# A change to a kernel

A Trainium2 kernel in raw Bass. Each change is traced through the code before it is run; then its result is given, and at the end why.

## The inputs

From the reference program:

~~~python
kernel_name = 'mk_conv_preact_d1_conv_nchw128_r4_7ad01b'
~~~

The reference program's inputs, by name, type and shape:

~~~text
x: float32 [32, 32, 110, 110]
L0_conv_conv_w: float32 [1, 32, 7, 7]
L0_conv_conv_b: float32 [1]
L0_conv_bn_g: float32 [1]
L0_conv_bn_b: float32 [1]
L0_conv_bn_m: float32 [1]
L0_conv_bn_v: float32 [1]
L0_conv_w_qkv: float32 [96, 32]
L0_conv_b_qkv: float32 [96]
L0_conv_w_o: float32 [32, 32]
L0_conv_b_o: float32 [32]
L0_conv_ln1_g: float32 [32]
L0_conv_ln1_b: float32 [32]
L0_conv_w1: float32 [64, 32]
L0_conv_b1: float32 [64]
L0_conv_w2: float32 [32, 64]
L0_conv_b2: float32 [32]
L0_conv_ln2_g: float32 [32]
L0_conv_ln2_b: float32 [32]
~~~

## The kernel

This version passes the check below. Parts that the changes do not touch are left out, as marked.

~~~python
import concourse.bass as bass
from concourse import mybir
from contextlib import ExitStack
def preact_conv_token_attention(
    nc, x, conv_w, conv_b, bn_g, bn_b, bn_m, bn_v, w_qkvT, b_qkv, w_oT, b_o, ln1_g, ln1_b,
    w1T, b1, w2T, b2, ln2_g, ln2_b, pos, const, out,
):
    f32, bf16, fp16, u32 = mybir.dt.float32, mybir.dt.bfloat16, mybir.dt.float16, mybir.dt.uint32
    ALU, ACT, AX = mybir.AluOpType, mybir.ActivationFunctionType, mybir.AxisListType.X
    B, C, H, _ = x.shape
    HW = H * H
    NB = 128 // C
    G = B // NB
    NH, HD = 8, C // 8
    K, HALF = 192, 96
    KS, DIL = 7, 5
    U = 30
    RQ, BLKS, BW = 30, 6, 5 * H
    XI, RT, RING = 4, 6, 40
    IW = RQ * H
    OUT_T, CUT = 11, (3 * H, 2 * H)
    FCH, FL = 32, 379
    PADDED = FCH * FL
    CW, CBLK = 5 * (H + 15), 7 * (55 * (H + 15) + 5)
    BASE, TALL = (0, 8, 15, 23), (8, 7, 8, 7)
    EPS = 1e-5
    SIGN_STEPS, EXACT_STEPS = 24, 2
    TOPK_STEPS = SIGN_STEPS + EXACT_STEPS
    table = [nc.dram_tensor(f"table{n}", [112 * NB * RQ * 4, C], f32).ap() for n in range(G)]
# ... lines 30 to 36 stand in the diff
        def sb(name, shape, dt=f32):
            return ctx.enter_context(nc.sbuf_tensor(name, shape, dt))
        def pb(name, shape, dt=f32):
            return ctx.enter_context(nc.psum_tensor(name, shape, dt))
        counted = {}
        def raised(name, per=1, step=1):
            s = ctx.enter_context(nc.semaphore(name))
            counted[s.name] = per, step
            return s
        def upto(s, g, k=None):
            per, step = counted[s.name]
            return step * (per * g + (per if k is None else k + 1))
        NCONST = const.shape[1]
        cst = sb("cst", [128, NCONST])
        at = [0]
        def take(p, n):
            v = cst[0:p, at[0]:at[0] + n]
            at[0] += n
            return v
        ident = take(128, 128)
        ones = take(128, 128)
        tri = take(H, H)
        blk = take(128, 128)
        head_pick = take(128, 8)
        iota_k = take(H, K)
        slot_col = take(HALF, 2)
        row_cols = take(H, 2)
        first_chunk = take(128, NB)
        tab_base = take(HALF, 8)
        imp_base = take(HALF, 8)
        bones_f = take(128, 128)
        bones = sb("bones", [128, 128], bf16)
        ident_b = sb("ident_b", [HALF, HALF], bf16)
        sel = sb("sel", [128, 8, HALF], bf16)
        zrow = sb("zrow", [H, H])
        w_conv = sb("w_conv", [128, 8, KS * OUT_T])
# ... lines 73 to 91 left out
        mom = sb("mom", [128, G * NB, 6])
# ... lines 93 to 112 left out
        hot_a = eq_cg[:].rearrange("p a b j -> p (a b j)")[:, 0:NB * K].rearrange("p (b k) -> p b k", k=K)
        hot = sb("hot", [H, NB, K], bf16)
# ... lines 115 to 123 left out
        tok_t = sb("tok_t", [128, K])
        qk_f = sb("qk_f", [128, 2, K])
        qk_p = sb("qk_p", [128, 2, 3, K], bf16)
        QR = sb("QR", [128, 2, 4 * NB, K], bf16)
        KR = sb("KR", [128, 4 * NB, K], bf16)
# ... lines 129 to 131 left out
        least_t = sb("least_t", [128, 2, K], bf16)
        pt = sb("pt", [HALF, 2, 2, NH // 2, K])
        o_t = sb("o_t", [128, K])
        rden = sb("rden", [HALF, NH])
        o_tok = sb("o_tok", [HALF, 2, NB, C])
        act_t = sb("act_t", [128, K])
        hid = sb("hid", [128, 2, K])
# ... lines 139 to 148 left out
        pp = pb("pp", [128, 512])
# ... lines 150 to 161 left out
        var_ok = raised("var_ok", NB)
        rstd_ok = raised("rstd_ok", NB)
        xn_ok = raised("xn_ok", 3 * NB)
        conv_ok = raised("conv_ok", 16)
        cv_cp = raised("cv_cp", 16)
        cv_w = [raised(f"cv_w{i}", NB, 16) for i in range(2)]
        y7_in = [raised(f"y7_in{b}", 1, 32) for b in range(NB)]
        y_ok = raised("y_ok", NB)
        gelu_ok = raised("gelu_ok")
        imp_ok = raised("imp_ok", 2)
        imp_w = raised("imp_w", 1, 16)
        flat_in = raised("flat_in", 1, 16)
        imp_in = raised("imp_in", 1, 16)
        th_ok = raised("th_ok", TOPK_STEPS)
        cnt_ok = raised("cnt_ok", TOPK_STEPS)
        cnt_sum = raised("cnt_sum", TOPK_STEPS)
        small_rd = raised("small_rd", TOPK_STEPS + 2)
        tsel_ok = raised("tsel_ok")
        tb_ok = raised("tb_ok")
        tot_ok = raised("tot_ok")
        off_ok = raised("off_ok")
        hot_ok = raised("hot_ok")
        pick_ok = raised("pick_ok")
        im_ok = raised("im_ok")
        part_ok = raised("part_ok")
        parts_w = raised("parts_w", 1, 16)
        idx_ok = raised("idx_ok")
        tok_in = raised("tok_in", 1, 24 * 16)
        diag_ok = raised("diag_ok")
        rep_ok = raised("rep_ok")
        tok_ok = raised("tok_ok")
        tokt_ok = raised("tokt_ok")
        tokt_cp = raised("tokt_cp")
        qkv_ok = raised("qkv_ok")
        qk_cp = raised("qk_cp", 2)
# ... lines 197 to 203 stand in the diff
        lt_tr = raised("lt_tr", NB)
        lt_cp = raised("lt_cp", NB)
        st_ok = raised("st_ok", 32)
        e_ok = raised("e_ok", 32)
        pv_ok = raised("pv_ok", 8)
        ot_cp = raised("ot_cp", 8)
        ot_tr = raised("ot_tr", 8)
        o_ok = raised("o_ok", 8)
        oa_tr = raised("oa_tr")
        oa_cp = raised("oa_cp")
        wo_ok = raised("wo_ok")
        v1_ok = raised("v1_ok")
        r1_ok = raised("r1_ok")
        t1_ok = raised("t1_ok")
        t1_tr = raised("t1_tr")
        t1_cp = raised("t1_cp")
        h_ok = raised("h_ok")
        h_cp = raised("h_cp")
        ff_ok = raised("ff_ok")
        v2_ok = raised("v2_ok")
        r2_ok = raised("r2_ok")
        t2_ok = raised("t2_ok")
        scat = raised("scat", 1, 8 * 16)
        rt_in = [raised(f"rt_in{i}", 1, 16) for i in range(RT)]
        ib_in = [raised(f"ib_in{i}", 2, 48) for i in range(2)]
        pad_w = raised("pad_w", 1, 64)
        rt_tr = raised("rt_tr", U)
        ib_ok = raised("ib_ok", U)
        wgt_ok = raised("wgt_ok", U)
        res_ok = raised("res_ok", U)
        fin_ok = raised("fin_ok", U)
        out_w = [raised(f"out_w{i}", 1, 64) for i in range(4)]
        own = {e: ctx.enter_context(nc.semaphore(f"own_{e}")) for e in ("dve", "act", "pool")}
        block = ctx.enter_context(nc.Block())
        LOAD, INTO, MOMENTS, NORMAL = -21, -11, -5, (-3, -2, -1)
# ... lines 239 to 245 stand in the diff
        TWO_BANKS = next(g for g in range(G + 1) if U * g + BACK > U * (G - 1) + INTO + U - 1)
        def back_bank(g, u):
            return xb if g >= TWO_BANKS and u % 2 else tr
        def at(slot, first, n=1):
            g, k = (slot - first) // U, (slot - first) % U
            return [(g, k)] if k < n and 0 <= g < G else []
        def images(slot, first, n=1):
            return [(g, b, slot - first - U * g - BASE[b]) for g in range(G) for b in range(NB)
                    if 0 <= slot - first - U * g - BASE[b] < n]
        score_at, turned_at, value_at, least_at, column_at = {}, {}, {}, {}, {}
        for b in range(NB):
            for d in range(4):
                score_at[5 * b + d] = 8 * b + 2 * d, 8 * b + 2 * d + 1
                turned_at[5 * b + 5 + d] = 8 * b + 2 * d, 8 * b + 2 * d + 1
                value_at[5 * b + 7 + d] = 2 * b + d // 2, d % 2
            least_at[5 * b + 3] = b
            column_at[5 * b + 4] = b
        rounds = [[] for _ in range(U)]
        round_end = {}
        for b in range(NB):
            for r in range(4):
                slot = BASE[b] + 2 * r
                if 2 * r + 1 < TALL[b]:
                    rounds[slot].append((4 * b + r, 0, 2))
                    rounds[slot + 1].append((4 * b + r, 2, 4))
                    round_end[slot + 1] = 4 * b + r
                else:
                    rounds[slot].append((4 * b + r, 0, 2))
                    rounds[slot].append((4 * b + r, 2, 4))
                    round_end[slot] = 4 * b + r
        def spans(u):
            parts = []
            for r in range(4 * u, 4 * u + 4):
                if parts and parts[-1][0] == r // RQ:
                    parts[-1][2] += H
# ... lines 281 to 295 left out
        def _(sp):
# ... lines 297 to 306 left out
            for b in range(NB):
                q = slice(C * b, C * b + C)
                for n, w in enumerate((wq, wk, wv)):
# ... lines 310 to 317 left out
            for n, v in enumerate((b_qkv[2 * C:3 * C], b_o, ln1_g, ln1_b, b2, ln2_g, ln2_b)):
                load(rep[:, n], v.rearrange("(o p c) -> o p c", o=1, p=1).broadcast_to([HALF, NB, C]))
            for n, v in enumerate((conv_b, bn_g, bn_b, bn_m, bn_v)):
                load(bn[:, n:n + 1], v.rearrange("(o c) -> o c", o=1).broadcast_to([H, 1]))
            sp.dma_start(parts_dram[:, :, :, H:120, :].rearrange("g q b i j -> (g q b) (i j)"),
                         y7[0:G * 3 * NB].rearrange("p b k j -> p (b k j)").bitcast(bf16)[:, 0:10 * H]).then_inc(pad_w, 16)
# ... lines 324 to 354 left out
                    sp.dma_start(dst, res[C * s:C * s + C, 10 * H * (n % 4):10 * H * (n % 4) + dst.shape[1] * BW
                                          ].rearrange("p (q r) -> p q r", r=BW)).then_inc(out_w[n % 4], 16)
            def round_out(g, r):
                b, q = r // 4, r // 2 % 2
                sp.wait_ge(cv_cp, upto(cv_cp, g, r))
                if g:
                    sp.wait_ge(y7_in[b], upto(y7_in[b], g - 1))
                sp.dma_start(conv_rows[2 * b + q, 0:KS * OUT_T * CW].rearrange("(p x) -> p x", x=CW), cvr[:, q, :]
                             ).then_inc(cv_w[q], 16)
            def taps_in(g, b):
                for q in range(2):
                    sp.wait_ge(cv_w[q], upto(cv_w[q], g, b))
                if g:
                    sp.wait_ge(y_ok, upto(y_ok, g - 1, b))
                else:
                    sp.wait_ge(pad_w, upto(pad_w, 0))
                for q in range(2):
                    taps = conv_rows[2 * b + q].rearrange("(k x) -> k x", k=KS)[:, 0:55 * (H + 15)]
                    sp.dma_start(y7[55 * q:55 * q + 55, b], taps.rearrange("k (p r) -> p k r", r=H + 15)[:, :, 0:H]
                                 ).then_inc(y7_in[b], 16)
            def imp_out(g):
                sp.wait_ge(imp_ok, upto(imp_ok, g))
                if g >= 2:
                    sp.wait_ge(tok_in, upto(tok_in, g - 2))
                    sp.wait_ge(imp_in, upto(imp_in, g - 2))
                sp.dma_start(imp_rows[g % 2], ge[:]).then_inc(imp_w, 16)
            def flat_load(g):
                sp.wait_ge(imp_w, upto(imp_w, g))
                sp.wait_ge(pad_w, upto(pad_w, 0))
                if g:
                    sp.wait_ge(cnt_ok, upto(cnt_ok, g - 1))
                sp.dma_start(flat[:], imp_flat[g % 2].rearrange("(p f) o -> p (f o)", f=FL)).then_inc(flat_in, 16)
            def imp_load(g):
                if g:
                    sp.wait_ge(im_ok, upto(im_ok, g - 1))
# ... lines 390 to 409 stand in the diff
                             parts[:].rearrange("p q b j -> p (q b) j")).then_inc(parts_w, 16)
            for s in SLOTS:
                for g, b, n in images(s, LOAD, 8):
                    if n % 2 == 0 and NB * g + b >= XI:
                        load_x(sp, NB * g + b, n // 2)
                for b in range(NB):
                    for g, n in at(s, IMPB[b]):
                        imp_parts_in(g, b)
                for g, n in at(s, BACK - 2, 2):
                    for u in range(4 * n, min(4 * n + 4, RT)):
                        back_in(g, u)
                for g, n in at(s, BACK + 1, U - RT):
                    back_in(g, n + RT)
                for g, n in at(s, INTO, U):
                    table_out(g, n)
                for g, n in at(s, 1, U):
                    if n in round_end and round_end[n] % 2:
                        round_out(g, round_end[n])
                for b in range(NB):
                    for g, n in at(s, TAPS[b]):
                        taps_in(g, b)
                for g, n in at(s, BACK + 1, U):
                    for o in range(12):
                        if (10 * o + 9) // 4 == n:
                            out_store(g, o)
                for g, n in at(s, IMP_OUT):
                    imp_out(g)
                for g, n in at(s, FLAT):
                    flat_load(g)
                for g, n in at(s, IMP_IN):
                    imp_load(g)
                for g, n in at(s, EMBED + 5):
                    rows_out(g)
                for g, n in at(s, EMBED + 7):
                    rows_back(g)
                for g, n in at(s, PARTS_OUT):
                    parts_out(g)
            for n in range(4):
                sp.wait_ge(out_w[n], upto(out_w[n], 3 * G - 1))
        NL = loads[0]
        @block.tensor
        def _(pe):
# ... lines 452 to 486 left out
            sc_read, pp_read, ms_read = ([], []), [], []
            def count(g, k):
                for value in backed[-1:]:
                    pe.wait_ge(res_ok, value)
# ... lines 491 to 493 left out
            def unit_back(g, u):
                n = U * g + u
                bank = back_bank(g, u)
                if bank is tr:
                    for value in backed[-1:]:
                        pe.wait_ge(res_ok, value)
                    for value in searched[-1:]:
                        pe.wait_ge(small_rd, value)
                    backed.append(upto(res_ok, g, u))
                else:
                    pe.wait_ge(xt_cp, upto(xt_cp, G - 1))
                    for value in backed_xb[-1:]:
                        pe.wait_ge(res_ok, value)
# ... lines 507 to 514 left out
                        pe.wait_ge(ib_in[b % 2], upto(ib_in[b % 2], g, b // 2))
                if u:
                    pe.wait_ge(wgt_ok, upto(wgt_ok, g, u - 1))
                elif g:
                    pe.wait_ge(wgt_ok, upto(wgt_ok, g - 1))
                at0 = 4 * H * u % (2 * IW)
                mm(ib[:, 0:4 * H], bones[:], imp_b[:, at0:at0 + 4 * H], start=True, stop=True).then_inc(ib_ok, 1)
            def thresholds(g):
                for value in backed[-1:]:
                    pe.wait_ge(res_ok, value)
                searched.append(upto(small_rd, g, TOPK_STEPS))
                pe.wait_ge(tsel_ok, upto(tsel_ok, g))
                mm(tr[0:H, THR:THR + NB], ones[:, 0:H], tsel[:], start=True, stop=True).then_inc(tb_ok, 1)
            def offsets(g):
                for value in backed[-1:]:
                    pe.wait_ge(res_ok, value)
                searched.append(upto(small_rd, g))
                pe.wait_ge(tot_ok, upto(tot_ok, g))
                mm(tr[0:H, OFFS:OFFS + 8], tri, tot[:], start=True, stop=True)
                mm(tr[0:H, TOTS:TOTS + 8], ones[0:H, 0:H], tot[:], start=True, stop=True).then_inc(off_ok, 1)
            def pick(g):
                pe.wait_ge(hot_ok, upto(hot_ok, g))
                for p in range(2):
                    for sem, value in sc_read[p][-1:]:
                        pe.wait_ge(sem, value)
                    sc_read[p].append((idx_ok, upto(idx_ok, g)))
                for half in range(2):
                    for b in range(NB):
                        last = mm(sc[0:HALF, half, 112 * b:112 * b + 112], hot[:, b, HALF * half:HALF * half + HALF],
                                  cs[:, b, :], start=True, stop=True)
                last.then_inc(pick_ok, 1)
            def moments_spread(g):
                pe.wait_ge(diag_ok, upto(diag_ok, g))
                for sem, value in pp_read[-1:]:
                    pe.wait_ge(sem, value)
                pp_read.append((tok_ok, upto(tok_ok, g)))
                mm(pp[0:HALF, 0:256], ones[0:C, 0:HALF], diag[:], start=True, stop=True).then_inc(rep_ok, 1)
            def tokens_turn(g):
                pe.wait_ge(tok_ok, upto(tok_ok, g))
                pp_read.append((tokt_cp, upto(tokt_cp, g)))
                for half in range(2):
                    last = nc.tensor.transpose(pp[:, HALF * half:HALF * half + HALF],
                                               tok2[g % 2][:, NB * half:NB * half + NB, :].rearrange("p b c -> p (b c)"), ident[0:HALF, 0:HALF])
                last.then_inc(tokt_ok, 1)
            def project(g):
                pe.wait_ge(tokt_cp, upto(tokt_cp, g))
                for p in range(2):
                    for sem, value in sc_read[p][-1:]:
                        pe.wait_ge(sem, value)
                    sc_read[p].append((qk_cp, upto(qk_cp, g, p)))
                pp_read.append((v_cp, upto(v_cp, g)))
                mm(sc[:, 0, 0:K], wq[:], tok_t[:], start=True, stop=True)
                mm(sc[:, 1, 0:K], wk[:], tok_t[:], start=True, stop=True)
                for half in range(2):
                    last = mm(pp[0:HALF, 128 * half:128 * half + 128], tok_t[:, HALF * half:HALF * half + HALF], wv[:],
                              start=True, stop=True)
                last.then_inc(qkv_ok, 1)
            def scores(g, j):
                b, hh, e, half = j // 8, (j // 4) % 2, (j // 2) % 2, j % 2
                if j == 0:
                    pe.wait_ge(rows_in, upto(rows_in, g))
                for sem, value in sc_read[0][-1:]:
                    pe.wait_ge(sem, value)
                sc_read[0].append((least_ok, upto(least_ok, g, j)))
                for n in range(2):
                    x = 4 * b + 2 * hh + n
                    last = mm(sc[0:HALF, 0, K * n:K * n + K], QR[:, e, x, HALF * half:HALF * half + HALF], KR[:, x, :],
                              start=True, stop=True)
                last.then_inc(s_ok, 1)
            def least_turn(g, b):
                pe.wait_ge(lp_ok, upto(lp_ok, g, b))
                for sem, value in sc_read[0][-1:]:
                    pe.wait_ge(sem, value)
                sc_read[0].append((lt_cp, upto(lt_cp, g, b)))
                for half in range(2):
                    last = mm(sc[:, 0, HALF * half:HALF * half + HALF],
                              least_p[:, 2 * half:2 * half + 2].rearrange("p e x -> p (e x)"), ident_b[:], start=True, stop=True)
                last.then_inc(lt_tr, 1)
            def turned(g, j):
                b, hh, e, kh = j // 8, (j // 4) % 2, (j // 2) % 2, j % 2
                bank = pp if kh else sc[:, 1]
                read = pp_read if kh else sc_read[1]
                if j % 8 == 0:
                    pe.wait_ge(lt_cp, upto(lt_cp, g, b))
                for sem, value in read[-1:]:
                    pe.wait_ge(sem, value)
                read.append((e_ok, upto(e_ok, g, j)))
                for n in range(2):
                    x = 4 * b + 2 * hh + n
                    mm(bank[0:HALF, K * n:K * n + K], KR[:, x, HALF * kh:HALF * kh + HALF], QR[:, e, x, :],
                       start=True, stop=False)
                    last = mm(bank[0:HALF, K * n:K * n + K], sel[:, 4 * e + 2 * hh + n, :], least_t[:, b % 2, :], start=False, stop=True)
                last.then_inc(st_ok, 1)
            def values(g, unit):
# ... lines 609 to 611 left out
                for sem, value in ms_read[-1:]:
                    pe.wait_ge(sem, value)
                ms_read.append((o_ok, upto(o_ok, g, unit)))
                pe.wait_ge(e_ok, upto(e_ok, g, 4 * unit + 3))
                for kh in range(2):
                    for q in range(4):
                        last = mm(ms[32 * q:32 * q + 32, 0:K], vpad[:, kh, NH * b + 4 * hh + q:NH * b + 4 * hh + q + 4, :].rearrange("p h d -> p (h d)"), pt[:, unit % 2, kh, q, :],
                                  start=kh == 0, stop=kh == 1, skip_group_check=True)
                last.then_inc(pv_ok, 1)
# ... lines 621 to 626 left out
            def mix(g):
                pe.wait_ge(o_ok, upto(o_ok, g))
                for sem, value in ms_read[-1:]:
                    pe.wait_ge(sem, value)
# ... lines 631 to 641 left out
            def feed(g):
                pe.wait_ge(t1_ok, upto(t1_ok, g))
                for sem, value in ms_read[-1:]:
                    pe.wait_ge(sem, value)
# ... lines 646 to 649 left out
            def feed_in(g):
                pe.wait_ge(t1_cp, upto(t1_cp, g))
                for sem, value in sc_read[1][-1:]:
                    pe.wait_ge(sem, value)
                sc_read[1].append((h_cp, upto(h_cp, g)))
                for pair in range(2):
                    last = mm(sc[:, 1, K * pair:K * pair + K], w1[:, pair, :], act_t[:], start=True, stop=True)
# ... lines 657 to 666 left out
            for s in SLOTS:
                if s == 0:
                    pe.wait_ge(dve_set, upto(dve_set, 0, 1))
                if s == EMBED:
# ... lines 671 to 673 left out
                for g, n in at(s, SCORES, U):
                    if n in turned_at:
                        turned(g, turned_at[n][0])
                for g, n in at(s, SCORES, U):
                    if n in score_at:
                        scores(g, score_at[n][0])
                for g, n in at(s, BACK, U):
                    unit_back(g, n)
                for g, n in at(s, SCORES, U):
# ... lines 683 to 686 left out
                for g, n in at(s, 0, U):
                    for part in rounds[n][0:1]:
                        conv_part(g, part[0], part[1], part[2])
                for g, n in at(s, BACK - 1, U):
                    spread(g, n)
                for g, n in at(s, SCORES, U):
                    if n in score_at:
                        scores(g, score_at[n][1])
# ... lines 695 to 706 left out
                for g, n in at(s, EMBED + 1):
                    moments_spread(g)
                for g, n in at(s, EMBED + 2):
                    tokens_turn(g)
                for g, n in at(s, EMBED + 3):
# ... lines 712 to 714 left out
                for g, n in at(s, 0, U):
                    for part in rounds[n][1:2]:
                        conv_part(g, part[0], part[1], part[2])
                for g, n in at(s, SCORES, U):
# ... lines 719 to 725 left out
        def _(act):
# ... lines 727 to 746 left out
            def round_copy(g, r):
# ... lines 748 to 751 left out
                rows = cvr[:, q, :].rearrange("p (r j) -> p r j", j=H + 15)[:, 3 * half:5 if half else 3, 15:H + 15]
                nc.scalar.copy(rows, cv[0:KS * OUT_T, 0:CUT[half]].rearrange("p (r j) -> p r j", j=H)).then_inc(cv_cp, 1)
# ... lines 754 to 767 left out
            def embed(g):
                act.wait_ge(tokt_ok, upto(tokt_ok, g))
                nc.scalar.copy(tok_t[:], pp[:, 0:K]).then_inc(tokt_cp, 1)
            def project(g):
# ... lines 772 to 774 left out
                A(qk_f[:, 0], sc[:, 0, 0:K], ACT.Identity, scale=-HD ** -0.5, bias=qk_bias[:, 0:1]).then_inc(qk_cp, 1)
                A(qk_f[:, 1], sc[:, 1, 0:K], ACT.Identity, bias=qk_bias[:, 1:2]).then_inc(qk_cp, 1)
            def least_turn(g, b):
# ... lines 778 to 782 left out
                nc.scalar.copy(least_t[:, b % 2, :], sc[:, 0, 0:K]).then_inc(lt_cp, 1)
            def exps(g, j):
                unit, e, kh = j // 4, (j // 2) % 2, j % 2
                act.wait_ge(st_ok, upto(st_ok, g, j))
                if j % 4 == 0 and unit >= 2:
                    act.wait_ge(pv_ok, upto(pv_ok, g, unit - 2))
                elif j % 4 == 0 and g:
                    act.wait_ge(pv_ok, upto(pv_ok, g - 1))
                bank = pp if kh else sc[:, 1]
                A(pt[:, unit % 2, kh, e:4:2, :], bank[0:HALF, 0:2 * K].rearrange("p (h q) -> p h q", q=K), ACT.Exp,
                  scale=-1.0).then_inc(e_ok, 1)
            def values(g, unit):
                act.wait_ge(pv_ok, upto(pv_ok, g, unit))
# ... lines 796 to 799 left out
                nc.scalar.copy(o_t[:], ms[:, 0:K]).then_inc(ot_cp, 1)
            def mix(g):
                act.wait_ge(oa_tr, upto(oa_tr, g))
                nc.scalar.copy(act_t[:], ms[:, 256:256 + K]).then_inc(oa_cp, 1)
            def feed(g):
                act.wait_ge(t1_tr, upto(t1_tr, g))
                nc.scalar.copy(act_t[:], ms[:, 256:256 + K]).then_inc(t1_cp, 1)
            def feed_in(g):
                act.wait_ge(h_ok, upto(h_ok, g))
                A(hid[:].rearrange("p a q -> p (a q)"), sc[:, 1, 0:2 * K], ACT.Relu, bias=b1_col[:]).then_inc(h_cp, 1)
# ... lines 810 to 812 left out
            for s in SLOTS:
# ... lines 814 to 818 left out
                for g, n in at(s, SCORES, U):
# ... lines 820 to 829 left out
                for g, n in at(s, SCORES, U):
# ... lines 831 to 841 left out
                for g, n in at(s, EMBED + 2):
                    embed(g)
                for g, n in at(s, EMBED + 3):
# ... lines 845 to 848 left out
        def _(pool):
# ... lines 850 to 855 left out
            def normalise(g, b, part):
                m = NB * g + b
                if part == 0:
# ... lines 859 to 861 left out
                lo, hi = 10 * part, 10 * part + 10
# ... lines 863 to 889 left out
            def split_qk(g):
                pool.wait_ge(qk_cp, upto(qk_cp, g))
                if g:
                    pool.wait_ge(rows_w, upto(rows_w, g - 1))
                link(gp.tensor_copy(qk_p[:, :, 0, :], qk_f[:]))
                link(gp.tensor_tensor(qk_f[:], qk_f[:], qk_p[:, :, 0, :], ALU.subtract))
                link(gp.tensor_copy(qk_p[:, :, 1, :], qk_f[:]))
                gp.tensor_tensor(qk_p[:, :, 2, :], qk_f[:], qk_p[:, :, 1, :], ALU.subtract).then_inc(split_ok, 1)
# ... lines 898 to 915 left out
            def scatter(g, part):
                pool.wait_ge(t2_ok, upto(t2_ok, g))
                for k in range(2 * part, 2 * part + 2):
# ... lines 919 to 921 left out
            for s in SLOTS:
# ... lines 923 to 925 left out
                for g, n in at(s, SCORES, U):
# ... lines 927 to 936 left out
                for g, n in at(s, EMBED + 4):
# ... lines 938 to 946 left out
                for part in range(3):
                    for g, b, n in images(s, NORMAL[part]):
                        normalise(g, b, part)
        @block.vector
        def _(dve):
# ... lines 952 to 987 left out
            def refine(g, k):
                dve.wait_ge(cnt_sum, upto(cnt_sum, g, k))
                step = 2.0 ** -(k + 1)
                v.tensor_scalar(th[:, 1:2], tr[:, COUNT + k:COUNT + k + 1], 2 * K - ALL - 0.5, -step, ALU.is_ge, ALU.mult
# ... lines 992 to 1002 left out
            def settle(g, k):
                dve.wait_ge(cnt_sum, upto(cnt_sum, g, k))
                step = 2.0 ** -k
                v.tensor_scalar(th[:, 1:2], tr[:, COUNT + k:COUNT + k + 1], K - 0.5, step, ALU.is_ge, ALU.mult).then_inc(small_rd, 1)
# ... lines 1007 to 1029 left out
            def find_ranks(g):
                dve.wait_ge(off_ok, upto(off_ok, g))
                post(v.tensor_copy(off[:, 0:8], tr[0:H, OFFS:OFFS + 8]))
                v.tensor_scalar(off[:, 8:12], tr[0:H, TOTS:TOTS + 4], -1.0, float(K), ALU.mult, ALU.add).then_inc(small_rd, 1)
# ... lines 1034 to 1059 left out
            def find_index(g, half):
# ... lines 1061 to 1069 left out
                for half in range(2):
                    ks = slice(NB * half, NB * half + NB)
                    rows = sc[0:HALF, half, 0:448].rearrange("p (b j) -> p b j", j=112)[:, :, 110]
                    offs = sc[0:HALF, half, 0:448].rearrange("p (b j) -> p b j", j=112)[:, :, 111]
                    post(v.scalar_tensor_tensor(pixf[:, 2, ks], rows, float(H), col[:, ks], op0=ALU.mult, op1=ALU.add))
# ... lines 1075 to 1078 left out
                sync()
                if g >= 2:
                    dve.wait_ge(scat, upto(scat, g - 2))
                v.tensor_copy(idx[:, g % 2], pixf[:]).then_inc(idx_ok, 1)
            def importance_sum(g, b):
                dve.wait_ge(y7_in[b], upto(y7_in[b], g))
                v.reduce_sum(yy[:, b], y7[:, b].rearrange("p k j -> p j k"), AX).then_inc(y_ok, 1)
            def importance(g, n):
                if n == 0:
                    dve.wait_ge(gelu_ok, upto(gelu_ok, g))
                b = slice(2 * n, 2 * n + 2)
                link(v.tensor_scalar(yy[:, b], ge[:, b], 1.0, None, ALU.add))
                v.reciprocal(ge[:, b], yy[:, b]).then_inc(imp_ok, 1)
            def diagonals(g):
                eye = ident[0:C, 0:C].unsqueeze(1).to_broadcast([C, NB, C])
                for half, kind in enumerate((0, 2)):
                    last = v.tensor_tensor(diag[:, 128 * half:128 * half + 128].rearrange("p (b c) -> p b c", c=C), eye,
                                           mom[0:C, NB * g:NB * g + NB, kind].unsqueeze(2).to_broadcast([C, NB, C]), ALU.mult)
                    if half == 0:
                        post(last)
                last.then_inc(diag_ok, 1)
            def embed(g):
                dve.wait_ge(tok_in, upto(tok_in, g))
                dve.wait_ge(rep_ok, upto(rep_ok, g))
                tok = tok2[g % 2]
                m = pp[0:HALF, 0:128].rearrange("p (b c) -> p b c", c=C)
                r = pp[0:HALF, 128:256].rearrange("p (b c) -> p b c", c=C)
                for half in range(2):
                    ks = slice(NB * half, NB * half + NB)
                    post(v.tensor_tensor(tok[:, ks], tok_x[:, g % 2, ks], m, ALU.subtract))
                sync()
                for half in range(2):
                    ks = slice(NB * half, NB * half + NB)
                    post(v.tensor_tensor(tok[:, ks], tok[:, ks], r, ALU.mult))
                sync()
                link(v.tensor_tensor(tok[:], tok[:], tok_imp[:].unsqueeze(2).to_broadcast([HALF, 8, C]), ALU.mult))
                v.tensor_tensor(tok[:], tok[:], tok_pos[:], ALU.add).then_inc(tok_ok, 1)
            def value_rows(g):
                dve.wait_ge(qkv_ok, upto(qkv_ok, g))
                for half in range(2):
                    last = v.tensor_tensor(vpad[:, half, 0:NB * NH, 0:HD],
                                           pp[0:HALF, 128 * half:128 * half + 128].rearrange("p (h d) -> p h d", d=HD),
                                           rep[:, 0].rearrange("p b (h d) -> p (b h) d", d=HD), ALU.add)
                    if half == 0:
                        post(last)
                last.then_inc(v_cp, 1)
            def least_of(g, j):
                b, hh, e, half = j // 8, (j // 4) % 2, (j // 2) % 2, j % 2
                dve.wait_ge(s_ok, upto(s_ok, g, j))
                if j % 8 == 0 and b >= 2:
                    dve.wait_ge(lp_ok, upto(lp_ok, g, b - 2))
                elif j % 8 == 0 and g:
                    dve.wait_ge(lp_ok, upto(lp_ok, g - 1, b + 2))
                v.tensor_reduce(least[:, b % 2, 2 * half + e, 2 * hh:2 * hh + 2],
                                sc[0:HALF, 0, 0:2 * K].rearrange("p (h q) -> p h q", q=K), AX, ALU.min).then_inc(least_ok, 1)
            def values(g, unit):
                b, hh = unit // 2, unit % 2
                dve.wait_ge(ot_tr, upto(ot_tr, g, unit))
                o = ms[0:HALF, 256:512].rearrange("p (h d) -> p h d", d=32)
                link(v.reciprocal(rden[:], o[:, :, HD]))
                for half in range(2):
                    h = slice(4 * half, 4 * half + 4)
                    last = v.tensor_tensor(o_tok[:, half, b, 16 * hh:16 * hh + 16].rearrange("p (h d) -> p h d", d=HD), o[:, h, 0:HD],
                                           rden[:, h].unsqueeze(2).to_broadcast([HALF, 4, HD]), ALU.mult)
                    if half == 0:
                        post(last)
                last.then_inc(o_ok, 1)
            halves = slice(0, NB), slice(NB, 2 * NB)
            def norm_first(y, bias, res_in, out_v):
                for half in range(2):
                    post(v.tensor_tensor(out_v[:, halves[half]], y[:, halves[half]], rep[:, bias], ALU.add))
                sync()
                link(v.tensor_tensor(out_v[:], out_v[:], res_in[:], ALU.add))
                link(v.reduce_sum(rs[:, 0, :], out_v[:], AX))
                link(v.tensor_scalar(rs[:, 0, :], rs[:, 0, :], 1.0 / C, None, ALU.mult))
                link(v.tensor_tensor(out_v[:], out_v[:], rs[:, 0, :].unsqueeze(2).to_broadcast([HALF, 8, C]), ALU.subtract))
                link(v.tensor_tensor(sq[:], out_v[:], out_v[:], ALU.mult))
                link(v.reduce_sum(rs[:, 3, :], sq[:], AX))
                return v.tensor_scalar(rs[:, 1, :], rs[:, 3, :], 1.0 / C, EPS, ALU.mult, ALU.add)
            def norm_last(gain, shift, out_v):
                link(v.tensor_tensor(out_v[:], out_v[:], rs[:, 2, :].unsqueeze(2).to_broadcast([HALF, 8, C]), ALU.mult))
# ... lines 1160 to 1179 left out
            for w in (ms, QR, KR, imp_b, least_p, w_conv, wq, wk, wv, wo, w1, w2, y7, vpad, zrow, xt, mom, cvr, rs):
# ... lines 1181 to 1183 left out
            sync()
            v.memset(X[64:128, :, 5 * BW:IW], 0.0).then_inc(x_pad, 1)
            v.memset(vpad[:, :, 0:NB * NH, HD:HD + 1], 1.0).then_inc(dve_set, 1)
            for n in range(8):
                piece(0, n)
            moments(0)
            dve.wait_ge(cst_in, upto(cst_in, 0))
            dve.wait_ge(w_in, upto(w_in, 0))
            for z in range(8):
                for s in range(4):
                    low = 4 * (z // 4 * 2 + z % 4) + s - OUT_T * (z // 4) - 3
                    t0, t1 = max(0, low), min(OUT_T - 1, low + KS - 1)
                    if t0 <= t1 and 4 * (z // 4 * 2 + z % 4) + s < 2 * OUT_T:
                        q = slice(C * s, C * s + C)
                        taps = w_conv[q, z].rearrange("p (k t) -> p k t", t=OUT_T)
                        post(v.tensor_copy(taps[:, :, t0:t1 + 1], w_small[q, :, t0 - low:t1 - low + 1]))
            for b in range(NB):
                post(v.tensor_copy(cs[:, b, 110:112], row_cols))
            sync()
            post(v.tensor_copy(ident_b[:], ident[0:HALF, 0:HALF]))
            for n in range(8):
                post(v.tensor_copy(sel[:, n, :], head_pick[:, n:n + 1].to_broadcast([128, HALF])))
            sync()
            v.tensor_copy(bones[:], bones_f).then_inc(dve_set, 1)
            for s in SLOTS:
                if s == 26:
                    dve.wait_ge(ready, 16 * NL)
                    link(v.tensor_scalar(bn[:, 7:8], bn[:, 4:5], EPS, None, ALU.add))
                    v.tensor_tensor(bn[:, 6:7], bn[:, 0:1], bn[:, 3:4], ALU.subtract).then_inc(dve_set, 1)
                if s == 29:
                    dve.wait_ge(bn_rstd, upto(bn_rstd, 0))
                    dve.wait_ge(dve_set, upto(dve_set, 0, 2))
                    link(v.tensor_tensor(bn[:, 5:6], bn[:, 1:2], bn[:, 7:8], ALU.mult))
                    link(v.tensor_scalar(bn[:, 6:7], bn[:, 6:7], bn[:, 5:6], bn[:, 2:3], ALU.mult, ALU.add))
                for g, n in at(s, SEARCH):
# ... lines 1219 to 1229 stand in the diff
                    settle(g, SIGN_STEPS + n)
                for g, b, n in images(s, INTO, 6):
                    if g or b:
                        for k in ((0, 1), (2,), (3,), (4,), (5,), (6, 7))[n]:
                            piece(NB * g + b, k)
                for g, n in at(s, SCORES, U):
                    if n in value_at and value_at[n][1]:
                        values(g, value_at[n][0])
                for b in range(NB):
                    for g, n in at(s, SUM[b]):
                        importance_sum(g, b)
                for g, n in at(s, GELU + 1):
                    importance(g, 0)
                    importance(g, 1)
                for g, n in at(s, MASKS - 1):
                    find_first(g)
                for g, n in at(s, MASKS):
                    find_masks(g)
                for g, n in at(s, RANKS):
                    find_ranks(g)
                for g, n in at(s, RANKS + 1):
                    find_hot(g)
                for g, n in at(s, INDEX):
                    find_index(g, 0)
                    find_index(g, 1)
                for g, n in at(s, REST):
                    find_rest(g)
                y = ms[0:HALF, 0:256].rearrange("p (k c) -> p k c", c=C)
                for g, n in at(s, EMBED):
                    diagonals(g)
                for g, n in at(s, EMBED + 1):
                    embed(g)
                for g, n in at(s, EMBED + 3):
                    value_rows(g)
                for g, n in at(s, MIX + 1):
                    dve.wait_ge(wo_ok, upto(wo_ok, g))
                    norm_first(y, 1, tok2[g % 2], ra).then_inc(v1_ok, 1)
                for g, n in at(s, MIX + 2):
                    dve.wait_ge(r1_ok, upto(r1_ok, g))
                    norm_last(2, 3, ra).then_inc(t1_ok, 1)
                for g, n in at(s, MIX + 5):
                    dve.wait_ge(ff_ok, upto(ff_ok, g))
                    norm_first(y, 4, ra, rb).then_inc(v2_ok, 1)
                for g, n in at(s, MIX + 6):
                    dve.wait_ge(r2_ok, upto(r2_ok, g))
                    link(norm_last(5, 6, rb))
                    v.tensor_tensor(rb[:], rb[:], tok_x[:, g % 2], ALU.add).then_inc(t2_ok, 1)
                for g, b, n in images(s, MOMENTS):
                    if g or b:
                        moments(NB * g + b)
def constants(H, C, NB, NH, K):
    import numpy as np
    def wide(a):
        a = np.asarray(a, np.float32)
        return np.concatenate([a, np.zeros((128 - a.shape[0], a.shape[1]), np.float32)])
    p = np.arange(128)
    rows = np.arange(H)
    slots = np.arange(96)
    return np.concatenate([wide(a) for a in (
        np.eye(128), np.ones((128, 128)), rows[:, None] < rows[None, :], p[:, None] // 32 == p[None, :] // 32,
        -1.0 * ((p[:, None] % 64 < 12) & (p[:, None] // 64 * 4 + p[:, None] % 4 == np.arange(8)[None, :])), np.tile(np.arange(K), (H, 1)),
        np.stack([slots, slots + 96], 1),
        np.stack([rows, 4 * (rows // 20 * 5 + rows % 5) + rows % 20 // 5], 1), p[:, None] == 32 * np.arange(NB)[None, :],
        np.tile(np.tile(np.arange(NB), 2) * 120, (96, 1)), np.tile(np.tile(np.arange(NB), 2) * 32 * 379, (96, 1)),
        (p[:, None] < 12) & (p[:, None] % NB == p[None, :] // C),
    )], axis=1).astype(np.float32)
def positions(seq_len, dim):
    import numpy as np
    pos = np.arange(seq_len, dtype=np.float32)[:, None]
    div = np.exp(np.arange(0, dim, 2, dtype=np.float32) * -(np.log(10000.0) / dim))
    pe = np.zeros((seq_len, dim), dtype=np.float32)
# ... lines 1301 to 1303 left out
def kernel(**inputs):
# ... lines 1305 to 1309 left out
    B, C, H, _ = a["x"].shape
# ... lines 1311 to 1321 left out
    args = [nc.dram_tensor(k, v.shape, mybir.dt.from_np(v.dtype), kind="ExternalInput").ap() for k, v in arrays.items()]
    out = nc.dram_tensor("out", a["x"].shape, mybir.dt.float32, kind="ExternalOutput").ap()
# ... lines 1324 to 1326 left out
~~~

## The check

Each version is built for the chip and then run in the instruction-level simulator with its race detector on. The run must end, and the outputs must be finite and agree with the reference within bounds. A version can fail by a data race, a semaphore race, a deadlock, NaN or inf, wrong values, a read of memory that it has not written, or a refusal by the build. The simulator fills memory that was never written with NaN and refuses most reads of bytes that still belong to an earlier tile. The race detector takes semaphore waits and drains, with what follows from them, as order. Queue order serves between TensorE's matmuls and transposes, except in the row-tile case below; on another engine it does not order a compute instruction's write after an earlier compute instruction's read, whatever the distance. It also counts as data races, when nothing orders them, two engines on one PSUM bank and 32-partition quadrant, reads included; two matmuls from different row tiles of one tiling mode into one bank and quadrant; and two Pool instructions in which different Q7 cores both read or both write the same 16 partitions, the cores being counted from each operand's start partition. A wait on an engine's compute instruction covers its earlier compute instructions. Most reads of SBUF or PSUM bytes last written under another tensor's name are refused, padding included.

## Change 1, to the kernel above

~~~diff
--- before.py
+++ after.py
@@ -30,7 +30,7 @@
     table_jn = [t.rearrange("(j x) c -> j (x c)", j=112) for t in table]
     conv_rows = nc.dram_tensor("conv_rows", [NB * 2, CBLK], f32).ap()
     imp_flat = [nc.dram_tensor(f"imp_flat{n}", [NB * PADDED, 1], f32).ap() for n in range(2)]
-    qk_rows = [nc.dram_tensor(f"qk_rows{n}", [6, 2, 4, 16 * K], bf16).ap() for n in range(G)]
+    qk_rows = [nc.dram_tensor(f"qk_rows{n}", [2, 9, 128 * K], bf16).ap() for n in range(G)]
     parts_dram = nc.dram_tensor("parts_dram", [G, 3, NB, 120, H], bf16).ap()
     ctx = ExitStack()
     with ctx:
@@ -197,7 +197,7 @@
         v_cp = raised("v_cp")
         split_ok = raised("split_ok")
         rows_w = raised("rows_w", 1, 6 * 16)
-        rows_in = raised("rows_in", 1, 36 * 16)
+        rows_in = raised("rows_in", 1, 16 * 16)
         s_ok = raised("s_ok", 32)
         least_ok = raised("least_ok", 32)
         lp_ok = raised("lp_ok", NB)
@@ -239,7 +239,7 @@
         TAPS, SUM, GELU, IMP_OUT, FLAT = (10, 17, 25, 31), (13, 20, 28, 33), 34, 36, 38
         SEARCH, IMP_IN, MASKS, RANKS, PICK, INDEX = 40, 58, 66, 67, 68, 68
         GATHER, REST, SPLIT, PARTS_OUT = 69, 74, (80, 84, 86), 90
-        EMBED, SCORES = 82, 90
+        EMBED, SCORES = 82, 92
         MIX, SCATTER, BACK = SCORES + 26, SCORES + 33, SCORES + 38
         IMPB = (BACK - 3, BACK + 1, BACK + 9, BACK + 16)
         SLOTS = range(INTO, U * G + BACK + 1)
@@ -390,20 +390,22 @@
                 sp.dma_start(imp[:], imp_rows[g % 2]).then_inc(imp_in, 16)
             def rows_out(g):
                 sp.wait_ge(split_ok, upto(split_ok, g))
-                for n in range(6):
-                    sp.dma_start(qk_rows[g][n].rearrange("a d (x c) -> x (a d) c", c=K), qk_p[:, n // 3, n % 3, :]
-                                 ).then_inc(rows_w, 16)
+                for part in range(3):
+                    for n, terms in enumerate((slice(3 * part, 3 * part + 3), slice(part, 9, 3))):
+                        sp.dma_start(qk_rows[g][n, terms].rearrange("t (p c) -> p t c", c=K),
+                                     qk_p[:, n, part:part + 1, :].to_broadcast([128, 3, K])).then_inc(rows_w, 16)
             def rows_back(g):
                 sp.wait_ge(rows_w, upto(rows_w, g))
                 if g:
                     sp.wait_ge(s_ok, upto(s_ok, g - 1))
                     sp.wait_ge(st_ok, upto(st_ok, g - 1))
-                for t in range(9):
-                    i, j = t // 3, 3 + t % 3
+                for n in range(2):
                     for odd in range(2):
-                        rows = slice(64 * odd + 4 * t, 64 * odd + 4 * t + 4)
-                        sp.dma_start(QR[rows, odd].rearrange("p x c -> p (x c)"), qk_rows[g][i, odd]).then_inc(rows_in, 16)
-                        sp.dma_start(KR[rows].rearrange("p x c -> p (x c)"), qk_rows[g][j, odd]).then_inc(rows_in, 16)
+                        for d in range(4):
+                            rows = slice(64 * odd + 9 * d, 64 * odd + 9 * d + 9)
+                            sp.dma_start(KR[rows] if n else QR[rows, odd],
+                                         qk_rows[g][n].rearrange("t (x e c) -> t x e c", e=8, c=K)[:, :, 4 * odd + d, :]
+                                         ).then_inc(rows_in, 16)
             def parts_out(g):
                 sp.wait_ge(part_ok, upto(part_ok, g))
                 sp.dma_start(parts_dram[g, :, :, 0:H, :].rearrange("q b i j -> i (q b) j"),
@@ -1219,11 +1221,14 @@
                     begin(g)
                 for g, n in at(s, SEARCH + SIGN_STEPS, EXACT_STEPS):
                     count(g, SIGN_STEPS + n)
+                for g, n in at(s, SCORES, U):
+                    if n in score_at:
+                        least_of(g, score_at[n][0])
                 for g, n in at(s, BACK, U):
                     unit_back(g, n)
                 for g, n in at(s, SCORES, U):
-                    for j in score_at.get(n, ()):
-                        least_of(g, j)
+                    if n in score_at:
+                        least_of(g, score_at[n][1])
                 for g, n in at(s, SEARCH, SIGN_STEPS):
                     refine(g, n)
                 for g, n in at(s, SEARCH + SIGN_STEPS, EXACT_STEPS):
~~~

### Trace

1. The diff, hunk by hunk.
- Hunk 1: `qk_rows` becomes `[2, 9, 128 * K]` bf16 per group.
- Hunk 2: `rows_in` steps by `16 * 16` in place of `36 * 16`.
- Hunk 3: `SCORES` goes from 90 to 92. MIX = 118, SCATTER = 125, BACK = 130 and IMPB = (127, 131, 139, 146) follow. EMBED and the slots before it stay.
- Hunk 4: `rows_out` writes each part three times by a broadcast source; `rows_back` fills QR and KR at partitions `64*odd + 9*d + t` with 16 DMAs.
- Hunk 5: on VectorE the first `least_of` of a slot moves ahead of `unit_back`.

2. Counts. `rows_out` issues 3 × 2 = 6 DMAs, matching `rows_w` at 6·16. `rows_back` issues 2 × 2 × 4 = 16 DMAs, matching 16·16. Both are waited only at full multiples of the step.

3. Layout of `rows_out`. For n = 0 the terms are 0–2, 3–5, 6–8, so term t holds q part t//3. For n = 1, `slice(part, 9, 3)` gives {0,3,6}, {1,4,7}, {2,5,8}, so term t holds k part t%3. All nine products appear, and each of the 18 rows is written once over 128·K elements. Only the source repeats, which the Trainium skill (DMA: Bandwidth & Descriptors) allows; partitions stay in dim 0.

4. Layout of `rows_back`. Old rows were `[a d (x c)]` written as `x (a d) c`, so source partition p = 8x + 4·odd + d. The new read `t (x e c) -> t x e c` with e = 4·odd + d picks the same p. Shapes are [9, 16, 192] on both sides. Rows 0–35 and 64–99 are filled as before, with q and k permuted alike, so the contraction is unchanged. Rows outside, and `QR[rows, 1 - odd]`, keep the memset of the setup loop over `QR, KR`. The waits on `rows_w`, `s_ok` and `st_ok` of g − 1 remain. The values hold.

5. The slot shift. With U = 30, SCORES moves from phase 0 to phase 2 and MIX from phase 26 to 28. The tail of group g now meets the fixed EMBED steps of g + 1 differently. For g = 0: `moments_spread(1)` is at slot 113, `tokens_turn(1)` at 114, PE `project(1)` at 115. `turned_at` has keys up to 5·3 + 5 + 3 = 23, which was slot 113 and is now 115. Keys 21, 22, 23 hold j = (26,27), (28,29), (30,31), now in slots 113, 114, 115. Odd j uses bank `pp`, which the EMBED steps also use.

6. Does `pp` stay ordered? The first `turned` of a slot is printed early. The second is not printed. The blocks left out include lines 683–686, 695–706 and 719–725; the last begins under `at(s, SCORES, U)` after the EMBED steps.

7. A constraint from the passing code places the second `turned`. `tokens_turn` appends `tokt_cp` to `pp_read` with no wait on `pp_read[-1]`, and `project` appends `v_cp` with none either. In the passing code slot 113 holds both `turned(g, 31)` and `moments_spread(g + 1)`.
- If `turned(31)` came after `moments_spread`, it would wait `tok_ok`, then `tokens_turn` at 114 would overwrite `pp[:, 0:K]` having waited only `tok_ok`. By the `pp` waits alone it would race `exps(31)`, unless a `values` call came first with `e_ok` at 4·7 + 3 = 31.
- `value_at` has keys 5b + 7, 5b + 8, so unit 7 is key 23, the same slot; a later `values(7)` would cover it. The position is therefore not fixed by this test, and both orders are traced.

8. Order X: second `turned` before the EMBED steps.
- Slot 113: `turned(27)` writes `pp`; `moments_spread(1)` waits `e_ok` for j = 27 and appends `tok_ok`.
- Slot 114: `turned(29)` waits `tok_ok`, writes `pp[0:96, 0:384]` and appends `e_ok` j = 29. Then `tokens_turn(1)` waits only `pe.wait_ge(tok_ok, ...)` and transposes into `pp[:, 0:192]`.
- ScalarE `exps(0, 29)` reads `pp[0:96, 0:384]` after `st_ok`. An `e_ok` wait between the two could come only from `values`, and key 22 is unit 6, which needs `e_ok` at j = 27. Unit 7 comes at key 23, slot 115. The j = 29 read is unordered with the transpose on the same bytes: a data race.

9. Order Y: second `turned` after the EMBED steps.
- Slot 113: `moments_spread(1)` waits `e_ok` j = 25 and appends `tok_ok`. `turned(27)` waits `tok_ok`, raised by VectorE `embed(1)` in slot 113, then writes `pp`.
- Slot 114: `turned(28)` uses `sc[:, 1]` and waits `sc_read[1][-1]`, `e_ok` j = 26. `tokens_turn(1)` then writes `pp` with only `tok_ok`. `exps(0, 27)` is covered if `values(0, 6)`, key 22, precedes it in slot 114. That is possible, since its call is not printed.
- If covered: `turned(29)` waits `tokt_cp` and writes `pp`. Slot 115: `turned(30)` waits `e_ok` j = 28. `project(1)` waits `tokt_cp`, then `sc_read[0][-1]` and `sc_read[1][-1]`. The latter is `e_ok` j = 30, appended by `turned(30)` at the top of the slot, and it covers `exps(29)`. So `pp` closes here, provided ScalarE reaches `exps(30)`.
- `turned(31)` waits `v_cp` from VectorE `value_rows(1)` in slot 115, which waits `qkv_ok`. VectorE `values` for key 23 is printed before `value_rows`: `if n in value_at and value_at[n][1]` calls `values(0, 7)`, which waits `ot_tr` of unit 7. That needs PE `values(0, 7)`, which needs `e_ok` j = 31, which needs `turned(31)`, which waits `v_cp` behind it on VectorE. With unit 7 at key 23 this would be a cycle.

10. Correction to steps 7–9. `value_at[5*b + 7 + d] = 2*b + d//2, d % 2` runs d over 0–3, so b = 3 gives keys 22, 23 for unit 6 and 24, 25 for unit 7. The cycle of step 9 dissolves: VectorE `values(0, 6)` in slot 115 needs `e_ok` j = 27, not j = 31. Step 7 now decides. In the passing code unit 7 begins at key 24, slot 114, alongside `tokens_turn`. By the `pp` waits alone, order Y survives there only if PE `values` precedes `tokens_turn`, which is also the condition that covers `exps(27)` in step 9. In order X, unit 6 at key 22 needs j = 27 only, so the race of step 8 stands.

11. Which order? ScalarE prints two `at(s, SCORES, U)` loops before `embed`, and PE has an early SCORES block at 683–686 that fits `values` and 695–706 that can hold the second `turned`. The last block fits `turned`, `least_turn` or the second `values` stage. Under Y, ScalarE must run `embed(1)` before `exps(29)` in slot 114, since `turned(29)` waits `tokt_cp`; if `exps(29)` is issued earlier in that queue, the engines deadlock. Only lines 845–848 could hold a later `exps`, and they are short and begin inside the EMBED + 3 loop.

12. Hunk 5. `least_of` waits `s_ok` and `lp_ok`; PE issues `scores[0]` before `unit_back`, so the new VectorE order matches. It reads `sc`, not `tr` or `xb`. No cycle forms.

13. Weighing. The layout and counts hold. The shift puts `turned(0, 29)` and `tokens_turn(1)` in slot 114 on `pp`, and the printed `tokens_turn` lacks a `pp_read` wait. Under X this is a race on every schedule; under Y a deadlock or a pass. The placing lines are left out. The forecast is a data race on `pp`.

Verdict before the run: it fails with a data race (chance of passing: 24 in 100).

### Result

The version failed with a data race.

~~~text
PsumBankConflict: PSUM bank conflict (core 0): Activation READ(pp) and the earlier PE WRITE(pp) both use PSUM bank 6, partitions 0-31, and nothing orders them: the earlier instruction is PE instruction #1098 and engine Activation is only synchronized with PE instructions through #1094.
Prior Instruction I-4289 :  PE Matmult out=[dt.float32@pp_set+96:[[512, 128], [1, 96]]] in=[dt.float32@cst_set:[[846, 96], [1, 96]], dt.float32@tok1_set+128:[[256, 96], [1, 128]]] start_tensor_calc=True stop_tensor_calc=True is_transpose=True tile_size=(128, 128) tile_position=(0, 0)  update:S[tokt_ok]++1
Current Instruction I-11924 : ACT Activation wait:S[st_ok]>=30 out=[dt.float32@pt_set+2304:[[3072, 96], [384, 2], [1, 192]]] in=[dt.float32@pp_set:[[512, 96], [1, 384]], 0, -1, 0] func=ActivationFunctionType.Exp  update:S[e_ok]++1
~~~

## Trying a fix

Step 8 found this fault. The PE transpose #1098, raising `tokt_ok`, is `tokens_turn(1)`; the ScalarE Exp waiting `st_ok` >= 30 is `exps(0, 29)`, both on `pp`. Reader waits are missing in `tokens_turn` and, for `exps(0, 31)`, `project`. `SCORES` 92 also puts `value_rows(1)` before unit 7 reads `vpad`.

~~~diff
--- before.py
+++ after.py
@@ -554,4 +554,6 @@
             def tokens_turn(g):
                 pe.wait_ge(tok_ok, upto(tok_ok, g))
+                for sem, value in pp_read[-1:]:
+                    pe.wait_ge(sem, value)
                 pp_read.append((tokt_cp, upto(tokt_cp, g)))
                 for half in range(2):
@@ -565,4 +567,6 @@
                         pe.wait_ge(sem, value)
                     sc_read[p].append((qk_cp, upto(qk_cp, g, p)))
+                for sem, value in pp_read[-1:]:
+                    pe.wait_ge(sem, value)
                 pp_read.append((v_cp, upto(v_cp, g)))
                 mm(sc[:, 0, 0:K], wq[:], tok_t[:], start=True, stop=True)
@@ -1118,4 +1122,6 @@
             def value_rows(g):
                 dve.wait_ge(qkv_ok, upto(qkv_ok, g))
+                if g:
+                    dve.wait_ge(pv_ok, upto(pv_ok, g - 1))
                 for half in range(2):
                     last = v.tensor_tensor(vpad[:, half, 0:NB * NH, 0:HD],
@@ -1265,5 +1271,5 @@
                 for g, n in at(s, EMBED + 1):
                     embed(g)
-                for g, n in at(s, EMBED + 3):
+                for g, n in at(s, EMBED + 5):
                     value_rows(g)
                 for g, n in at(s, MIX + 1):
~~~

The two waits order both `pp` overwrites after their Exp reads. `value_rows(1)` moves to slot 117 and waits `pv_ok` of unit 7, likely issued by PE in slot 116, so `vpad` keeps group 0 until then. `v_cp` still precedes the first `values` at `SCORES + 7`. The new risk is a cycle if ScalarE issues `exps` after `embed` or `project`, which its printed loops make unlikely, or another left-out reader exposed by the shift of `SCORES` and `BACK`. Chance of passing: 68 in 100.

The patched version passed the check.

The run confirms that the four edits together pass; no hunk was run alone, and the patched version was not run on a chip. The wait in `tokens_turn` cures the reported race, and the change stays whole. PE now holds both `pp` overwrites for the Exp reads, and `value_rows` runs two slots later. The slots of PE `values` and the place of `exps` before `embed` and `project` rested on left-out lines.

## Why change 1 failed

The rule comes from the message and the Trainium skill, PSUM — Partial Sum Buffer: two engines must not use one bank and quadrant unordered. Before the change the last `pp` user of a group, j = 31, fell in slot 113, likely ahead of `moments_spread`, whose `pp_read[-1]` wait on `e_ok` also protected `tokens_turn`. At `SCORES = 92` the wait on `tok_ok` holds nothing back, since `turned(0, 29)` had already awaited it.

The rule for `vpad` is the same for data: a write must come after the last read of the old values. At `SCORES = 90` unit 7 of group 0 began in slot 114, before `value_rows(1)` in slot 115; the change moved it to slot 116. No run showed this fault or the one in `project`; both are read from the code, with the place of PE `values` in left-out lines.

A chip can be harmed: that page reports status 1004 and wrong reads on a collision, and the transposes can overwrite scores the Exp still needs.

The trace in hindsight. Step 8 decided it. It rested on left-out call lines; the result settles order X and drops step 9's order Y and step 11's deadlock.

False: step 7, "`value_at` has keys 5b + 7, 5b + 8, so unit 7 is key 23" (the keys run from 5b + 7 to 5b + 10), and step 8, "Unit 7 comes at key 23, slot 115". Unit 6 holds keys 22, 23 and unit 7 keys 24, 25, slots 116 and 117. Step 9's cycle came from this; step 10 corrected it.

The trace did not follow order X into slot 115, where `project(1)` likely meets `exps(0, 31)`; the patched version adds that wait. It also did not check `vpad`, which `value_rows(1)` overwrites in slot 115, ahead of the slots of unit 7 of group 0; the patched version moves that call to slot 117 and waits on `pv_ok`.

To carry over. When one stage's slot offset moves against another stage that shares a PSUM or SBUF tensor, list every writer and reader of that tensor slot by slot in the overlap. Check that each writer is ordered after every earlier reader, by its own wait or by one that it follows. An order that came from a neighbour's wait or from an earlier slot is sound, but it can be lost when the slots shift, so it must be traced again.
